# A change to a kernel

A Trainium2 kernel in raw Bass. Each change is traced through the code before it is run; then its result is given, and at the end why.

## The inputs

The reference program's inputs, by name, type and shape:

~~~text
L0_attn_hidden: float32 [4, 1024, 256]
L0_attn_Wq: float32 [256, 256]
L0_attn_Wk: float32 [256, 256]
L0_attn_Wv: float32 [256, 256]
L0_attn_Wo: float32 [256, 256]
L0_ffn_gate_w: float32 [8, 256]
L0_ffn_lb_bias: float32 [8]
L0_ffn_expert_gate_w: float32 [8, 128, 256]
L0_ffn_expert_up_w: float32 [8, 128, 256]
L0_ffn_expert_down_w: float32 [8, 256, 128]
L0_ffn_shared_gate_w: float32 [256, 256]
L0_ffn_shared_up_w: float32 [256, 256]
L0_ffn_shared_down_w: float32 [256, 256]
~~~

## The kernel

This version passes the check below. Parts that the changes do not touch are left out, as marked.

~~~python
from contextlib import ExitStack
import concourse.bass as bass
from concourse import mybir
F32 = mybir.dt.float32
F32R = mybir.dt.float32r
I32 = mybir.dt.int32
BF16 = mybir.dt.bfloat16
ALU = mybir.AluOpType
ACT = mybir.ActivationFunctionType
AX = mybir.AxisListType
P = 128
D = 256
KT = D // P
H, HD = 16, 16
WIN = 64
GT = 256
TPG = GT // P
BPG = GT // WIN
HPT = P // HD
QH = HPT // 2
E = 8
# ... lines 22 to 24 left out
K = 2
# ... lines 26 to 35 left out
def layer(nc, x, wqkvo, wgate, bias, wffn, identity, consts, out):
    T = x.shape[0]
    NT = T // P
    NG = T // GT
    GPB = 1024 // GT
    XC = 8
    NS = wffn.shape[1] - E
# ... lines 43 to 45 left out
    NW = E + NS
    at, NCONST = constants(T)
    with ExitStack() as ctx:
        def sb(name, shape, dt=F32):
            return ctx.enter_context(nc.sbuf_tensor(name, shape, dt))
        def sem(name):
            return ctx.enter_context(nc.semaphore(name))
        def f(ap):
            return ap.bitcast(F32)
# ... lines 55 to 58 left out
        wF = [sb(f"wF{a}", [P, E + NS, 6 * P], F32R) for a in range(2)]
        bd = sb("bd", [P, 2, KT, BPG, QH, WIN])
        kT = sb("kT", [P, 2, KT, BPG + 1, WIN])
        vt = sb("vt", [P, 2, TPG, H, 2 * HD])
        vm = sb("vm", [P, 2, TPG, H, 2 * HD])
# ... lines 64 to 72 stand in the diff
        qs = sb("qs", [P, KT * GT])
        oT = sb("oT", [P, 2, 2, BPG, WIN], F32R)
# ... lines 75 to 82 left out
        identf = sb("identf", [P, P])
# ... lines 84 to 90 stand in the diff
        cst = sb("cst", [P, NCONST])
        before = sb("before", [P, P], BF16)
        onesb = sb("onesb", [P, P], BF16)
# ... lines 94 to 105 stand in the diff
        counts = sb("counts", [P, 4, E])
# ... lines 107 to 112 left out
        ps = ctx.enter_context(nc.psum_tensor("ps", [P, 8, 512], F32))
        S = [ps[:, 2 * i:2 * i + 2, :] for i in range(2)]
# ... lines 115 to 129 left out
        wsum = probs[:, 1, 640:640 + E]
        few = probs[:, 1, 704:704 + E * NT].rearrange("p (e k) -> p e k", e=E)
        def const(name):
            return cst[:, at[name][0]:at[name][0] + at[name][1]]
# ... lines 134 to 139 left out
        PV, RT, BANK_A, BANK_B = 4, 5, 6, 7
# ... lines 141 to 146 left out
        s_masks, s_bd2 = sem("masks_ready"), sem("first_q_by_other_heads")
        s_w = sem("weights_loaded")
        s_id, s_const = sem("identity_loaded"), sem("constants_loaded")
        s_wf = [sem(f"ffn_weights_loaded_{i}") for i in range(2)]
# ... lines 151 to 153 left out
        s_pad = sem("padding_zeroed")
# ... lines 155 to 163 left out
        s_kp, s_k = sem("k_in_psum"), sem("k_copied")
        s_vp, s_v = sem("v_in_psum"), sem("v_copied")
        s_halo = sem("key_halo_copied")
        s_S, s_R, s_RT = sem("scores_in_psum"), sem("block_maxima"), sem("maxima_transposed")
        s_nm, s_nh, s_nl = sem("neg_max"), sem("neg_max_hi"), sem("neg_max_lo")
        s_mr = [sem("mrow_loaded_0"), sem("mrow_loaded_1")]
# ... lines 170 to 173 left out
        s_wo, s_x2 = sem("attention_out_in_psum"), sem("x2_ready")
        s_zTp, s_zTh, s_zTl = sem("zT_in_psum"), sem("zT_hi"), sem("zT_lo")
# ... lines 176 to 182 stand in the diff
        s_zin, s_ysc = [sem(f"rows_loaded_{i}") for i in range(4)], [sem(f"rows_out_{i}") for i in range(4)]
# ... lines 184 to 191 left out
        s_rt, s_cs, s_tot = sem("routing_step"), sem("column_sums"), sem("totals_in_psum")
        s_wFh, s_wFl = sem("expert_weights_hi"), sem("expert_weights_lo")
# ... lines 194 to 204 left out
        def after(eng, s, value):
            if not isinstance(value, int) or value > 0:
                eng.wait_ge(s, value)
        def weights_at(w):
            return (w + E) % NW
# ... lines 210 to 214 left out
        def sweep_tiles(eng, tile, begin=None):
# ... lines 216 to 225 left out
        with nc.Block() as block:
            @block.sync
            def _(eng):
# ... lines 229 to 236 left out
                eng.dma_start(biasb[:, :], bias.partition_broadcast(P)).then_inc(s_const, 16)
# ... lines 238 to 241 left out
                eng.wait_ge(s_w2, 16)
# ... lines 243 to 256 stand in the diff
                    dst = zT_dram[G] if isinstance(G, int) else zT_dram[bass.ds(G, 1), :, :].rearrange("o p c -> p (o c)")
                    eng.dma_start(dst, f(zT[:, :, :, :]).rearrange("p a k c -> p (a k c)")).then_inc(s_zst, 16)
                def step(g, turn, place, par, old, ahead):
                    for n in range(BPG):
                        if ahead or n < BPG - 1:
                            load_mrow(BPG * g + n + 1, (n + 1) % 2)
                        if n == 3 and 3 <= g <= NW:
                            load_weights(g - 1)
# ... lines 265 to 271 stand in the diff
                    eng.wait_ge(s_zst, 32)
# ... lines 273 to 316 left out
            def _(eng):
                count = [0]
                def chain(ins):
                    count[0] += 1
                    ins.then_inc(s_pool, 1)
                    eng.wait_ge(s_pool, count[0])
                chain(eng.memset(mhalf[:, :], -0.5))
                chain(eng.memset(epsb[:, :], EPS))
                def rstd_of(which, value):
                    eng.wait_ge(s_st[which], TPG * value)
                    eng.tensor_tensor(rstd[:, which, :], mv[:, which, :, 1], epsb[:, :], ALU.add).then_inc(s_ve[which], 1)
                    eng.wait_ge(s_ve[which], value)
# ... lines 329 to 334 stand in the diff
                        sl = maskf[lo:lo + 64, c:c + 64]
                        chain(eng.affine_select(out=sl, in_=sl, compare_op=ALU.is_ge, fill=MASKED, base=base,
                                                pattern=[[q, WIN]], channel_multiplier=-q))
                chain(eng.tensor_copy(window_mask[:, :], maskf[:, :]))
                chain(eng.memset(maskf[:, 0:64], MASKED))
                chain(eng.tensor_copy(mask_first[:, :], maskf[:, :]))
# ... lines 341 to 359 stand in the diff
                            eng.indirect_dma_start(z_slots, bass.IndirectOffsetOnAxis(ap=slot[:, c, j, t:t + 1], axis=0),
# ... lines 361 to 379 stand in the diff
                def rows_out(q8, m8, first, last):
# ... lines 381 to 392 left out
            def _(eng):
# ... lines 394 to 400 left out
                def transposes(src, out_bank, s_done):
                    for k in range(KT):
                        for t in range(TPG):
                            mm = eng.transpose(bank(out_bank)[:, k, t * P:(t + 1) * P],
                                               src[:, t, k * P:(k + 1) * P], identf[:, :])
                    mm.then_inc(s_done, 1)
# ... lines 407 to 436 stand in the diff
                        mm.then_inc(s_vp, 1)
                def scores_of(b, par, n, mask):
# ... lines 439 to 449 left out
                    mm.then_inc(s_S, 1)
                def maxima_T(b, n):
                    eng.wait_ge(s_R, b + 1)
                    if n is not None:
# ... lines 454 to 462 stand in the diff
                    eng.wait_ge(s_P, b + 1)
# ... lines 464 to 472 left out
                def pvT_of(b):
                    eng.wait_ge(s_pvc, b + 1)
                    for c in range(KT):
                        mm = eng.transpose(ps[:, PV, (KT + c) * P:(KT + c + 1) * P], pvs[:, c * P:(c + 1) * P],
                                           identf[:, :])
                    mm.then_inc(s_pvT, 1)
                def oT_of(b):
                    eng.wait_ge(s_o, b + 1)
                    eng.transpose(o_T, o[:, :], identf[:, :]).then_inc(s_oTp, 1)
# ... lines 482 to 488 stand in the diff
                                         lambda b: wA[:, b, 3, c, :], c == 0, c == 1)
                        mm.then_inc(s_wo, 1)
# ... lines 491 to 508 stand in the diff
                    eng.matmul(out[0], onesb[:, :], seen[:, :], start=False, stop=True)
                    eng.matmul(out[1], before[:, :], one[1], start=True, stop=False)
                    eng.matmul(out[1], onesb[:, :], one[0], start=False, stop=False)
                    eng.matmul(out[1], onesb[:, :], seen[:, :], start=False, stop=True).then_inc(s_cum, 1)
                def step(g, turn, place, par, old, ahead):
                    for n in range(BPG):
                        b = BPG * g + n
                        n2, par2 = (n + 1) % BPG, par if n < BPG - 1 else 1 - par
                        if ahead or n < BPG - 1:
                            if n == BPG - 1:
                                eng.wait_ge(s_bd, g + 2)
                                eng.wait_ge(s_k, g + 2)
                                eng.wait_ge(s_halo, g + 1)
                            if old or n:
# ... lines 523 to 556 stand in the diff
                    for i in range(12):
                        eng.matmul(ps[:, 2, :], mrow[:, 0, 0:P], mrow[:, 1, :], start=True, stop=True)
# ... lines 559 to 561 left out
                    q_of(0)
                    eng.wait_ge(s_wAl, 2)
# ... lines 564 to 571 stand in the diff
                    scores_of(0, 0, 0, mask_first)
                    eng.wait_ge(s_v, 1)
# ... lines 574 to 587 left out
                def down(i):
# ... lines 589 to 591 left out
                    for t in range(TPG):
                        mm = product(bank(2 + e)[:, t, :], lambda a: hh[:, e, a, t * P:(t + 1) * P],
                                     lambda b: wF[b][:, E + e, 4 * P:6 * P], True, True)
# ... lines 595 to 605 stand in the diff
# ... lines 606 to 609 left out
# ... lines 610 to 616 stand in the diff
                    logits_of(NG - 1)
                    gate_up(5)
# ... lines 619 to 625 stand in the diff
                    eng.matmul(ps[:, RT, 288:288 + E], onesb[:, :], seen[:, :], start=True, stop=True).then_inc(s_cnt, 1)
                sweep(eng, step, prologue, epilogue)
                for i in range(6, NS * GA - 2):
                    down(i)
# ... lines 630 to 638 stand in the diff
                def weights(e, a, c0, c1):
                    return wF[a][:, bass.ds(e, 1), c0:c1].rearrange("p o c -> p (o c)")
# ... lines 641 to 697 left out
            def _(eng):
                def flat(ap):
                    return ap.rearrange("p a k c -> p (a k c)")
# ... lines 701 to 715 stand in the diff
                    eng.wait_ge(s_qs, G + 1)
                def q_by_heads(G, par, heads, last=QH - 1):
                    for h in heads:
                        spread = eng.activation(bd[:, par, :, :, h, :],
                                                qs[:, :].rearrange("p (m n q) -> p m n q", m=KT, n=BPG),
                                                ACT.Copy, scale=const("quad")[:, h:h + 1])
                        if h == last:
                            spread.then_inc(s_bd, 1)
                def k_copy(G, par, at=BANK_A):
                    eng.wait_ge(s_kp, G + 1)
                    eng.copy(kT[:, par, :, 1:BPG + 1, :].rearrange("p k b c -> p k (b c)"),
                             ps[:, at, :].rearrange("p (a c) -> p a c", a=2)).then_inc(s_k, 1)
                def exp_of(b, n, first):
                    eng.wait_ge(s_M, b + 1)
                    if not (first and n < 2):
                        eng.wait_ge(s_pv, b - 1)
                    eng.activation(probs[:, n % 2, :], S[n % 2].rearrange("p a c -> p (a c)"), ACT.Exp,
                                   scale=HD ** -0.5).then_inc(s_P, 1)
                def pv_copy(b):
                    eng.wait_ge(s_pv, b + 1)
                    eng.copy(pvs[:, :], pv.rearrange("p r q -> p (r q)")).then_inc(s_pvc, 1)
                def oT_hi(b, n):
                    eng.wait_ge(s_oTp, b + 1)
                    eng.copy(oT[:, 0, :, n, :], o_T.rearrange("p (c q) -> p c q", c=2)).then_inc(s_oTh, 1)
# ... lines 740 to 743 left out
                def step(g, turn, place, par, old, ahead):
                    for n in range(BPG):
# ... lines 746 to 780 stand in the diff
# ... lines 781 to 826 left out
                def rows_hi(t, q, m):
                    eng.wait_ge(s_T, t + 1)
                    after(eng, s_g1, t - 1)
                    eng.copy(z1[:, m % 2, 0, :], ps[:, 4 + m % 2, 0:D]).then_inc(s_zh, 1)
                for i in range(6, NS * GA):
                    silu_of(i)
                    if i == NS * GA - 1:
                        rows_hi(0, 0, 0)
# ... lines 835 to 841 stand in the diff
# ... lines 842 to 874 left out
            def _(eng):
# ... lines 876 to 879 left out
                def statistics(which, G):
                    for t in range(TPG):
                        eng.bn_stats(stats[:, which, t, :], xs[:, bass.ds(TPG * G + t, 1), :].rearrange("p o d -> p (o d)")
                                     ).then_inc(s_bn[which], 1)
                    for t in range(TPG):
                        wait_apart(eng, s_bn[which], TPG * G + t + 1)
                        eng.bn_aggr(mv[:, which, t, :], stats[:, which, t, :]).then_inc(s_st[which], 1)
# ... lines 887 to 895 left out
                def maxima(b, n):
                    eng.wait_ge(s_S, b + 1)
                    eng.tensor_reduce(rmax[:, n % 2, 0:32], S[n % 2].rearrange("p a (c q) -> p (a c) q", q=32), AX.X,
                                      ALU.max, apply_transpose=True).then_inc(s_R, 1)
                def neg_max(b, n):
                    eng.wait_ge(s_RT, b + 1)
                    eng.tensor_reduce(negm[:, n % 2, :], ps[0:32, RT, 0:P].rearrange("p (g q) -> p q g", g=4), AX.X,
                                      ALU.max, negate=True).then_inc(s_nm, 1)
# ... lines 904 to 910 stand in the diff
                    eng.reciprocal(rden[:, :], pvT[:, :, HD]).then_inc(s_rc, 1)
                    eng.wait_ge(s_rc, b + 1)
                    eng.tensor_tensor(o[:, :].rearrange("p (h d) -> p h d", h=HPT), pvT[:, :, 0:HD],
                                      rden[:, :].unsqueeze(2).to_broadcast([P, HPT, HD]), ALU.mult).then_inc(s_o, 1)
# ... lines 915 to 918 left out
                def residual(G):
                    eng.wait_ge(s_wo, TPG * (G + 1))
                    for t in range(TPG):
# ... lines 922 to 930 stand in the diff
                    eng.tensor_reduce(logits[:, bass.ds(TPG * G, TPG), :],
                                      ps[:, BANK_B, 0:32].rearrange("p (t a e) -> p t e a", t=2, a=2), AX.X,
                                      ALU.add).then_inc(s_lg, 1)
                def link(ins, value):
                    ins.then_inc(s_rk, 1)
                    eng.wait_ge(s_rk, value)
                def comparisons(G):
                    lg = logits[:, bass.ds(TPG * G, TPG), :]
                    other = lg.unsqueeze(2).to_broadcast([P, TPG, E, E])
# ... lines 940 to 1018 stand in the diff
                        eng.memset(v[:, :, :, :, HD:2 * HD].rearrange("p a t h d -> p (a t h) d"), 1.0).then_inc(s_v1, 1)
                    eng.memset(kT[:, 0, :, 0, :], 0.0).then_inc(s_v1, 1)
# ... lines 1021 to 1051 left out
                def hidden_of(i):
                    eng.wait_ge(s_sg, i + 1)
                    after(eng, s_hl, i - 1)
                    e = i % NS
                    eng.tensor_tensor(hf[:, e, :], sg[:, e, :], ps[:, e, GT:2 * GT], ALU.mult).then_inc(s_hf, 1)
                def accumulate(i):
# ... lines 1058 to 1061 left out
                    eng.tensor_tensor(xg, xg, ps[:, 2 + e, :], ALU.add).then_inc(s_acc, 1)
# ... lines 1063 to 1066 left out
                def epilogue():
# ... lines 1068 to 1095 stand in the diff
                    accumulate(2)
                    hidden_of(4)
                    hidden_lo_of(4)
                    accumulate(3)
# ... lines 1100 to 1111 stand in the diff
                def link(ins):
                    count[0] += 1
                    ins.then_inc(s_rt, 1)
                    eng.wait_ge(s_rt, count[0])
                tokens, tiles, tiles_end, mean_w = (counts[:, i, :] for i in range(4))
# ... lines 1117 to 1160 left out
                                           over_tiles(const("expert")), ALU.is_equal))
# ... lines 1162 to 1282 left out
~~~

## The check

Each version is built for the chip and then run in the instruction-level simulator with its race detector on. The run must end, and the outputs must be finite and agree with the reference within bounds. A version can fail by a data race, a semaphore race, a deadlock, NaN or inf, wrong values, a read of memory that it has not written, or a refusal by the build. The simulator fills memory that was never written with NaN and refuses most reads of bytes that still belong to an earlier tile. The race detector takes semaphore waits and drains, with what follows from them, as order. Queue order serves between TensorE's matmuls and transposes, except in the row-tile case below; on another engine it does not order a compute instruction's write after an earlier compute instruction's read, whatever the distance. It also counts as data races, when nothing orders them, two engines on one PSUM bank and 32-partition quadrant, reads included; two matmuls from different row tiles of one tiling mode into one bank and quadrant; and two Pool instructions in which different Q7 cores both read or both write the same 16 partitions, the cores being counted from each operand's start partition. A wait on an engine's compute instruction covers its earlier compute instructions. Most reads of SBUF or PSUM bytes last written under another tensor's name are refused, padding included.

## Change 1, to the kernel above

~~~diff
--- before.py
+++ after.py
@@ -64,9 +64,10 @@
         probs = sb("probs", [P, 2, KT * HPT * WIN])
         wraw = probs[:, :, :].rearrange("p a c -> p (a c)")
         mrow = sb("mrow", [P, 2, HPT * WIN], F32R)
+        shift = sb("shift", [P, 2, HPT * WIN], BF16)
         rmax = sb("rmax", [P, 2, P])
         negm = sb("negm", [32, 2, 32])
-        negs = sb("negs", [2 * 32, 2, 32], F32R)
+        negs = sb("negs", [2 * 32, 2, 32], BF16)
         pvs = sb("pvs", [P, 2 * KT * WIN])
         rden = sb("rden", [P, HPT])
         o = sb("o", [P, P])
@@ -84,7 +85,7 @@
         identb = sb("identb", [P, P], BF16)
         window_mask = sb("window_mask", [P, P], BF16)
         mask_first = sb("mask_first", [P, P], BF16)
-        ones2 = sb("ones2", [P, 2, P], F32R)
+        onesf = sb("onesf", [P, P])
         logits = sb("logits", [P, NT, E])
         biasb = sb("biasb", [P, E])
         wraw_of = sb("wraw_of", [P, 2, 6 * P])
@@ -94,12 +95,11 @@
         cmp_gt, cmp_eq = sb("cmp_gt", [P, TPG, E, E]), sb("cmp_eq", [P, TPG, E, E])
         maskf = cmp_gt[:, :, :, :].rearrange("p t e f -> p (t e f)")
         rank = sb("rank", [P, TPG, E])
-        chosen = sb("chosen", [P, K, TPG, E])
+        chosen = sb("chosen", [P, 2, K, TPG, E])
         sel = sb("sel", [P, NT, E], BF16)
         seen = sb("seen", [P, E], BF16)
+        picked = sb("picked", [P, K + 1, TPG, E])
         slots = sb("slots", [P, TPG, E])
-        slot_of = sb("slot_of", [P, K, TPG, E])
-        slot_f = sb("slot_f", [P, K, TPG])
         slot = sb("slot", [P, GPB, K, TPG], I32)
         fill = sb("fill", [P, ZR])
         fill_at = sb("fill_at", [P, E], I32)
@@ -176,7 +176,8 @@
         s_lgp, s_lg = sem("logits_in_psum"), sem("logits_ready")
         s_zst = sem("zT_stored")
         s_tok = sem("tokens_numbered")
-        s_rk, s_cum, s_sl, s_ix, s_sc = (sem("ranking_step"), sem("places_in_psum"), sem("slot_step"),
+        s_pl = sem("places_step")
+        s_rk, s_cum, s_sl, s_ix, s_sc = (sem("ranking_step"), sem("places_in_psum"), sem("places_copied"),
                                          sem("slots_ready"), [sem(f"rows_scattered_{i}") for i in range(GPB)])
         s_cnt, s_fo, s_fill, s_tab, s_tw = (sem("counts_in_psum"), sem("fill_places"), sem("tiles_filled"),
                                             sem("tile_table"), sem("tile_weights"))
@@ -243,14 +244,15 @@
                 for i in range(2, XC):
                     load_x(i)
                 def load_weights(w):
-                    after(eng, s_wFl, w - 1)
+                    after(eng, s_wFl, 2 * (w - 1))
                     eng.dma_start(wraw_of[:, w % 2, :], wffn[:, weights_at(w), :]).then_inc(s_wf[w % 2], 16)
                 load_weights(0)
                 load_weights(1)
                 def load_mrow(b, pb):
-                    eng.wait_ge(s_nl, b + 1)
-                    eng.dma_start(f(mrow[0:P:32, pb, :]).rearrange("m (a c) -> m a c", c=32),
-                                  f(negs[:, pb, :])).then_inc(s_mr[pb], 16)
+                    for part, ready in enumerate((s_nh, s_nl)):
+                        eng.wait_ge(ready, b + 1)
+                        eng.dma_start(shift[32 * part:P:64, pb, :].rearrange("m (a c) -> m a c", c=32),
+                                      negs[32 * part:32 * part + 32, pb, :]).then_inc(s_mr[pb], 16)
                 def store_zt(G):
                     eng.wait_ge(s_zTl, G + 1)
                     eng.wait_ge(s_zTh, G + 1)
@@ -265,7 +267,7 @@
                         if n == 1 and old >= 2:
                             store_zt(g - 2)
                 def prologue():
-                    eng.wait_ge(s_pad, 1)
+                    eng.wait_ge(s_pad, 3)
                     load_mrow(0, 0)
                 def epilogue():
                     eng.wait_ge(s_S, BPG * NG)
@@ -329,6 +331,7 @@
                     eng.tensor_tensor(rstd[:, which, :], rstd[:, which, :], mhalf[:, :], ALU.pow).then_inc(s_rs[which], 1)
                 eng.memset(f(mrow[:, :, :]), 0.0).then_inc(s_pad, 1)
                 eng.memset(rmax[:, :, :], 0.0).then_inc(s_pad, 1)
+                eng.memset(shift[:, :, :], 0.0).then_inc(s_pad, 1)
                 chain(eng.memset(maskf[:, :], 0.0))
                 for lo in (0, 64):
                     for c, q, base in ((0, 1, -1), (64, -1, 0)):
@@ -341,19 +344,35 @@
                 rstd_of(0, 1)
                 eng.wait_ge(s_id, 16)
                 eng.tensor_copy(identb[:, :], identf[:, :]).then_inc(s_masks, 1)
-                chain(eng.memset(f(ones2[:, :, :]), 0.0))
-                for c in range(4):
-                    chain(eng.memset(f(ones2[32 * c:32 * c + 32, c % 2, :]), 1.0))
+                eng.memset(onesb[:, :], 1.0).then_inc(s_masks, 1)
+                chain(eng.memset(onesf[:, :], 1.0))
                 rstd_of(0, 2)
                 eng.wait_ge(s_const, 48)
                 chain(eng.tensor_copy(before[:, :], const("before")))
-                chain(eng.memset(onesb[:, :], 1.0))
                 chain(eng.memset(fill[:, 0:D], 0.0))
                 chain(eng.memset(fill[:, D:D + 1], 1.0 * K * T))
                 chain(eng.memset(fill[:, D + 1:D + 2], -1.0))
                 eng.memset(seen[:, :], 0.0).then_inc(s_setup, 1)
                 eng.wait_ge(s_setup, 1)
+                def places(G, c):
+                    eng.wait_ge(s_rk, 8 * (G + 1))
+                    eng.tensor_tensor(picked[:, K, :, :], chosen[:, G % 2, 0, :, :],
+                                      const("expert").unsqueeze(1).to_broadcast([P, TPG, E]), ALU.mult).then_inc(s_pl, 1)
+                    eng.wait_ge(s_sl, G + 1)
+                    eng.tensor_tensor(picked[:, 0:K, :, :], slots[:, :, :].unsqueeze(1).to_broadcast([P, K, TPG, E]),
+                                      chosen[:, G % 2, :, :, :], ALU.mult).then_inc(s_pl, 1)
+                    eng.tensor_tensor(seen[:, :], seen[:, :], sel[:, TPG * G, :], ALU.add).then_inc(s_pl, 1)
+                    eng.wait_ge(s_pl, 8 * G + 3)
+                    eng.tensor_tensor(seen[:, :], seen[:, :], sel[:, TPG * G + 1, :], ALU.add).then_inc(s_pl, 1)
+                    for n, w in ((5, 4), (6, 2), (7, 1)):
+                        eng.tensor_tensor(picked[:, :, :, 0:w], picked[:, :, :, 0:w], picked[:, :, :, w:2 * w],
+                                          ALU.add).then_inc(s_pl, 1)
+                        eng.wait_ge(s_pl, 8 * G + n)
+                    eng.tensor_copy(slot[:, c, :, :], picked[:, 0:K, :, 0]).then_inc(s_ix, 1)
+                    eng.tensor_copy(z[:, c, :, D + 1], picked[:, K, :, 0]).then_inc(s_pl, 1)
                 def scatter(G, c):
+                    places(G, c)
+                    eng.wait_ge(s_pl, 8 * (G + 1))
                     eng.wait_ge(s_ix, G + 1)
                     for t in range(TPG):
                         for j in range(K):
@@ -361,19 +380,20 @@
                                                    z[:, c, t, :], None, bounds_check=E * REGION - 1,
                                                    oob_is_err=False).then_inc(s_sc[c], 16)
                 def step(g, turn, place, par, old, ahead):
-                    if not isinstance(g, int) or g + 3 < NG:
-                        rstd_of(0, g + 4)
-                    if old == 3:
-                        if turn:
-                            eng.wait_ge(s_sc[place], 64 * turn)
-                        scatter(g - 3, (place + 1) % GPB)
+                    if g and g + 2 < NG:
+                        rstd_of(0, g + 3)
+                    if g >= GPB:
+                        scatter(g - GPB, place)
                     if old:
+                        if g > GPB:
+                            eng.wait_ge(s_sc[(g - 1) % GPB], 64 * ((g - 1) // GPB))
                         rstd_of(1, g)
                 def prologue():
                     rstd_of(0, 3)
                 def epilogue():
+                    scatter(NG - 4, 0)
+                    rstd_of(1, NG)
                     scatter(NG - 3, 1)
-                    rstd_of(1, NG)
                     scatter(NG - 2, 2)
                     scatter(NG - 1, 3)
                 sweep(eng, step, prologue, epilogue)
@@ -407,30 +427,30 @@
                 def yT_of(G):
                     eng.wait_ge(s_yz[0], TPG * (G + 1))
                     transposes(y, BANK_A, s_yTp)
-                def q_of(G, chunks=range(KT)):
-                    if 0 in chunks:
+                def q_of(G, chunks=range(KT), ks=range(KT)):
+                    if 0 in chunks and 0 in ks:
                         eng.wait_ge(s_yTl, G + 1)
                     for m in chunks:
-                        for k in range(KT):
+                        for k in ks:
                             mm = product(bank(BANK_A)[:, m, :], lambda a: wA[:, a, 0, k, m * P:(m + 1) * P],
                                          lambda b: yT[:, b, k, :], k == 0, k == KT - 1)
                     if KT - 1 in chunks:
                         mm.then_inc(s_qp, 1)
-                def k_of(G, chunks=range(KT), to=BANK_A):
-                    if 0 in chunks and to == BANK_A:
+                def k_of(G, chunks=range(KT), ks=range(KT), to=BANK_A):
+                    if 0 in chunks and 0 in ks and to == BANK_A:
                         eng.wait_ge(s_qs, G + 1)
                     for m in chunks:
-                        for k in range(KT):
+                        for k in ks:
                             mm = product(bank(to)[:, m, :], lambda a: wA[:, a, 1, k, m * P:(m + 1) * P],
                                          lambda b: yT[:, b, k, :],
                                          k == 0, k == KT - 1)
                     if KT - 1 in chunks:
                         mm.then_inc(s_kp, 1)
-                def v_of(G, tiles=range(TPG), read=s_k):
-                    if 0 in tiles:
+                def v_of(G, tiles=range(TPG), ks=range(KT), read=s_k):
+                    if 0 in tiles and 0 in ks:
                         eng.wait_ge(read, G + 1)
                     for t in tiles:
-                        for k in range(KT):
+                        for k in ks:
                             mm = product(bank(BANK_A)[:, t, :], lambda a: yT[:, a, k, t * P:(t + 1) * P],
                                          lambda b: wA[:, b, 2, k, :], k == 0, k == KT - 1)
                     if TPG - 1 in tiles:
@@ -454,9 +474,9 @@
                         eng.wait_ge(s_nm, b)
                     eng.transpose(ps[:, RT, 0:P], rmax[:, (n or 0) % 2, :], identf[:, :]).then_inc(s_RT, 1)
                 def shift_of(b, g, n):
-                    eng.wait_ge(s_mr[n % 2], 16 * (2 * g + n // 2 + 1))
+                    eng.wait_ge(s_mr[n % 2], 32 * (2 * g + n // 2 + 1))
                     for c in range(2):
-                        mm = eng.matmul(S[n % 2][:, c, :], ones2[:, c, :], mrow[:, n % 2, :],
+                        mm = eng.matmul(S[n % 2][:, c, :], onesb[64 * c:64 * c + 64, :], shift[64 * c:64 * c + 64, n % 2, :],
                                         start=False, stop=True, skip_group_check=True)
                     mm.then_inc(s_M, 1)
                 def pv_of(b, par, n, wait):
@@ -482,7 +502,7 @@
                 def wo_of(G, tiles=range(TPG)):
                     if 0 in tiles:
                         eng.wait_ge(s_oTl, BPG * (G + 1))
-                        after(eng, s_lg, G)
+                        after(eng, s_zTl, G)
                     for t in tiles:
                         for c in range(2):
                             mm = product(bank(BANK_B)[:, t, :], lambda a: oT[:, a, c, 2 * t:2 * t + 2, :].rearrange("p b q -> p (b q)"),
@@ -491,18 +511,22 @@
                 def zT_of(G, c):
                     eng.wait_ge(s_x2, TPG * (G + 1))
                     eng.wait_ge(s_yz[1], TPG * (G + 1))
+                    after(eng, s_lg, G)
                     transposes(z[:, c], BANK_B, s_zTp)
-                def logits_of(G):
-                    eng.wait_ge(s_zTl, G + 1)
-                    for t in range(TPG):
+                def logits_of(G, tiles=range(TPG)):
+                    if 0 in tiles:
+                        eng.wait_ge(s_zTl, G + 1)
+                    for t in tiles:
                         for k in range(KT):
                             for a in range(2):
                                 mm = eng.matmul(ps[:, BANK_B, 16 * t:16 * t + 16], zT[:, a, k, t * P:(t + 1) * P],
                                                 wG[:, a, k, :, :].rearrange("p a e -> p (a e)"),
                                                 start=(k == 0 and a == 0), stop=(k == KT - 1 and a == 1))
-                    mm.then_inc(s_lgp, 1)
+                    if TPG - 1 in tiles:
+                        mm.then_inc(s_lgp, 1)
                 def places_of(G):
-                    eng.wait_ge(s_rk, 10 * G + 8)
+                    eng.wait_ge(s_rk, 8 * (G + 1))
+                    after(eng, s_ix, G)
                     one = [sel[:, bass.ds(TPG * G + t, 1), :].rearrange("p o e -> p (o e)") for t in range(TPG)]
                     out = [ps[:, RT, 256 + E * t:256 + E * (t + 1)] for t in range(TPG)]
                     eng.matmul(out[0], before[:, :], one[0], start=True, stop=False)
@@ -523,34 +547,45 @@
                                 eng.wait_ge(s_P, b)
                             first = n == BPG - 1 and place == GPB - 1
                             scores_of(b + 1, par2, n2, mask_first if first else window_mask)
+                        shift_of(b, g, n)
                         if n == 1:
                             eng.wait_ge(s_v, g + 1)
                         if old or n:
                             pv_of(b - 1, 1 - par if n == 0 else par, (n - 1) % BPG, old or n > 1)
-                        if ahead and n < 3:
-                            (q_of, k_of, v_of)[n](g + 1, (0,))
+                        project = (q_of, k_of, v_of)[n] if ahead and n < BPG - 1 else None
+                        if project:
+                            project(g + 1, (0,), (0,))
+                        if n == 1 and not ahead:
+                            logits_of(g - 2)
+                        if old == 3 and n == (3 if ahead else 2):
+                            places_of(g - 3)
+                        if ahead or n < BPG - 1:
+                            if n == 0 and old == 3:
+                                eng.wait_ge(s_sl, g - 3)
+                            maxima_T(b + 1, n2)
+                        if project:
+                            project(g + 1, (0,), (1,))
+                        if n == 3 and ahead and old >= 2:
+                            eng.wait_ge(s_x2, TPG * g)
+                            logits_of(g - 2, (0,))
+                        if old or n:
+                            pvT_of(b - 1)
+                        if n == 3 and ahead and old >= 2:
+                            logits_of(g - 2, (1,))
                         if n == 3 and ahead == 2:
                             eng.wait_ge(s_v, g + 2)
                             yT_of(g + 2)
-                        if old or n:
-                            pvT_of(b - 1)
-                        if n == 1 and old == 3:
-                            eng.wait_ge(s_sl, 5 * (g - 3) + 1)
-                        if ahead or n < BPG - 1:
-                            maxima_T(b + 1, n2)
-                        shift_of(b, g, n)
+                        if project:
+                            project(g + 1, (1,))
+                        if n == 1 and not ahead:
+                            eng.wait_ge(s_lg, g - 1)
                         if n in (1, 2) and old:
                             wo_of(g - 1, (n - 1,))
-                        if ahead and n < 3:
-                            (q_of, k_of, v_of)[n](g + 1, (1,))
+                        if n == 0 and old >= 2:
+                            zT_of(g - 2, (place - 2) % GPB)
                         if old or n:
                             oT_of(b - 1)
-                        if n == 0 and old >= 2:
-                            logits_of(g - 2)
-                        if n == 0 and old == 3:
-                            eng.wait_ge(s_nm, b + 2)
-                            places_of(g - 3)
-                        if n == 3 and old:
+                        if n == 3 and not ahead:
                             zT_of(g - 1, (place - 1) % GPB)
                 def prologue():
                     eng.wait_ge(s_pad, 1)
@@ -564,8 +599,7 @@
                     k_of(0, to=BANK_B)
                     eng.wait_ge(s_wAl, 3)
                     v_of(0, read=s_qs)
-                    eng.wait_ge(s_masks, 1)
-                    eng.wait_ge(s_pad, 2)
+                    eng.wait_ge(s_masks, 2)
                     eng.wait_ge(s_bd, 1)
                     eng.wait_ge(s_bd2, 2)
                     eng.wait_ge(s_k, 1)
@@ -595,11 +629,12 @@
                     mm.then_inc(s_yd, 1)
                 def epilogue():
                     pv_of(BPG * NG - 1, 1, BPG - 1, True)
-                    eng.wait_ge(s_wFl, NW)
+                    eng.wait_ge(s_wFl, 2 * NW)
                     gate_up(0)
                     pvT_of(BPG * NG - 1)
                     logits_of(NG - 2)
                     eng.wait_ge(s_nm, BPG * NG)
+                    eng.wait_ge(s_sl, NG - 3)
                     places_of(NG - 3)
                     gate_up(1)
                     oT_of(BPG * NG - 1)
@@ -610,7 +645,6 @@
                     gate_up(3)
                     zT_of(NG - 1, GPB - 1)
                     down(2)
-                    eng.wait_ge(s_ix, NG - 2)
                     places_of(NG - 2)
                     gate_up(4)
                     down(3)
@@ -619,7 +653,6 @@
                     down(4)
                     gate_up(6)
                     down(5)
-                    eng.wait_ge(s_ix, NG - 1)
                     places_of(NG - 1)
                     gate_up(7)
                     eng.wait_ge(s_ix, NG)
@@ -630,9 +663,7 @@
                     gate_up(i + 2)
                     if i == 11:
                         eng.wait_ge(s_cs, 1)
-                        for c in range(2):
-                            mm = eng.matmul(ps[:, BANK_B, 0:E], f(ones2[:, c, :]), wsum, start=c == 0, stop=c == 1)
-                        mm.then_inc(s_tot, 1)
+                        eng.matmul(ps[:, BANK_B, 0:E], onesf[:, :], wsum, start=True, stop=True).then_inc(s_tot, 1)
                 expert_regs = [eng.alloc_register(f"expert_{m}") for m in range(8)]
                 def experts_of(first, half):
                     eng.load(expert_regs[4 * half:4 * half + 4], tile_ei[0:1, bass.ds(first, 4)])
@@ -701,15 +732,17 @@
                 def hi_of(dst, src_bank, s_in, s_out, G):
                     eng.wait_ge(s_in, G + 1)
                     eng.copy(dst, ps[:, src_bank, :].rearrange("p (a c) -> p a c", a=2)).then_inc(s_out, 1)
-                def v_copy(G, par):
+                def v_copy(G, par, parts=(0, 1, 2, 3)):
                     if isinstance(G, int) and G == 0:
                         eng.wait_ge(s_v1, 4)
                     eng.wait_ge(s_vp, G + 1)
                     src = ps[:, BANK_A, :].rearrange("p (t h d) -> p t h d", t=TPG, d=HD)
-                    eng.copy(vt[:, par, :, :, 0:HD], src)
-                    eng.copy(vm[64:P, par, :, :, 0:HD], src[0:64])
-                    eng.copy(vm[0:64, par, 1, :, 0:HD], src[64:P, 0])
-                    eng.copy(vm[0:64, 1 - par, 0, :, 0:HD], src[64:P, 1]).then_inc(s_v, 1)
+                    if 0 in parts:
+                        eng.copy(vt[:, par, :, :, 0:HD], src)
+                    if 1 in parts:
+                        eng.copy(vm[64:P, par, :, :, 0:HD], src[0:64])
+                        eng.copy(vm[0:64, par, 1, :, 0:HD], src[64:P, 0])
+                        eng.copy(vm[0:64, 1 - par, 0, :, 0:HD], src[64:P, 1]).then_inc(s_v, 1)
                 def q_copy(G):
                     eng.wait_ge(s_qp, G + 1)
                     eng.copy(qs[:, :], ps[:, BANK_A, :]).then_inc(s_qs, 1)
@@ -746,35 +779,36 @@
                         if old == 0 and n == 0:
                             eng.wait_ge(s_wAl, 4)
                         b = BPG * g + n
+                        exp_of(b, n, old == 0)
+                        if old or n:
+                            pv_copy(b - 1)
+                        if n == 0 and ahead:
+                            q_copy(g + 1)
                         if n == 0 and old >= 2:
                             zT_hi(g - 2, old >= 3)
-                        if old or n:
-                            pv_copy(b - 1)
                         if n == 1 and ahead:
-                            eng.wait_ge(s_k, g + 1)
-                            eng.copy(kT[:, 1 - par, :, 0, :], kT[:, par, :, BPG, :]).then_inc(s_halo, 1)
-                            q_by_heads(g + 1, 1 - par, (2,))
+                            q_by_heads(g + 1, 1 - par, (1, 2))
+                            k_copy(g + 1, 1 - par)
+                        if n == 2 and ahead:
+                            v_copy(g + 1, 1 - par, (0,))
+                        if n == 3 and 2 <= g < NW + 2:
+                            w = g - 2
+                            eng.wait_ge(s_wf[w % 2], 16 * (w // 2 + 1))
+                            eng.copy(wF[0][:, weights_at(w), :], wraw_of[:, w % 2, :]).then_inc(s_wFh, 1)
                         if n == 3 and ahead == 2:
                             hi_of(yT[:, 0, :, :], BANK_A, s_yTp, s_yTh, g + 2)
-                        exp_of(b, n, old == 0)
-                        if n == 0 and ahead:
-                            q_copy(g + 1)
-                        if n == 1 and ahead:
-                            k_copy(g + 1, 1 - par)
                         if old or n:
                             if n in (1, 3) and old:
                                 eng.wait_ge(s_wo, TPG * (g - 1) + (n + 1) // 2)
                             oT_hi(b - 1, (n - 1) % BPG)
                         if n == 0 and ahead:
-                            q_by_heads(g + 1, 1 - par, (0, 1))
+                            q_by_heads(g + 1, 1 - par, (0,))
                         if n == 1 and ahead:
                             q_by_heads(g + 1, 1 - par, (3,))
+                            eng.wait_ge(s_k, g + 1)
+                            eng.copy(kT[:, 1 - par, :, 0, :], kT[:, par, :, BPG, :]).then_inc(s_halo, 1)
                         if n == 2 and ahead:
-                            v_copy(g + 1, 1 - par)
-                        if n == 3 and 2 <= g < NW + 2:
-                            w = g - 2
-                            eng.wait_ge(s_wf[w % 2], 16 * (w // 2 + 1))
-                            eng.copy(wF[0][:, weights_at(w), :], wraw_of[:, w % 2, :]).then_inc(s_wFh, 1)
+                            v_copy(g + 1, 1 - par, (1, 2, 3))
                 def prologue():
                     def weights_hi(w):
                         eng.copy(wA[:, 0, w, :, :].rearrange("p k c -> p (k c)"),
@@ -835,7 +869,7 @@
                         rows_hi(1, 0, 1)
                     hidden_hi_of(i)
                     if i == 6:
-                        eng.wait_ge(s_rk, 10 * NG)
+                        eng.wait_ge(s_rk, 8 * NG)
                         eng.activation(esc, logits[:, :, :], ACT.Sigmoid).then_inc(s_esc, 1)
                 eng.wait_ge(s_wo, TPG * NG)
                 eng.wait_ge(s_zst, 16 * NG)
@@ -904,7 +938,7 @@
                     eng.wait_ge(s_nm, b + 1)
                     eng.tensor_copy(negs[0:32, n % 2, :], negm[:, n % 2, :]).then_inc(s_nh, 1)
                     eng.wait_ge(s_nh, b + 1)
-                    eng.tensor_tensor(negs[32:64, n % 2, :], negm[:, n % 2, :], f(negs[0:32, n % 2, :]),
+                    eng.tensor_tensor(negs[32:64, n % 2, :], negm[:, n % 2, :], negs[0:32, n % 2, :],
                                       ALU.subtract).then_inc(s_nl, 1)
                 def o_of(b):
                     eng.wait_ge(s_pvT, b + 1)
@@ -922,9 +956,10 @@
                         xt = xs[:, TPG * G + t, :]
                         eng.tensor_tensor(xt, xt, ps[:, BANK_B, t * D:(t + 1) * D], ALU.add).then_inc(s_x2, 1)
                     eng.wait_ge(s_x2, TPG * (G + 1))
-                def split_weights(w):
+                def split_weights(w, half):
                     eng.wait_ge(s_wFh, w + 1)
-                    eng.tensor_tensor(wF[1][:, weights_at(w), :], wraw_of[:, w % 2, :], f(wF[0][:, weights_at(w), :]),
+                    c = slice(3 * P * half, 3 * P * (half + 1))
+                    eng.tensor_tensor(wF[1][:, weights_at(w), c], wraw_of[:, w % 2, c], f(wF[0][:, weights_at(w), c]),
                                       ALU.subtract).then_inc(s_wFl, 1)
                 def logits_add(G):
                     eng.wait_ge(s_lgp, G + 1)
@@ -940,79 +975,72 @@
                     own = lg.unsqueeze(3).to_broadcast([P, TPG, E, E])
                     lower = const("lower").rearrange("p (e f) -> p e f", e=E).unsqueeze(1).to_broadcast([P, TPG, E, E])
                     eng.wait_ge(s_lg, G + 1)
-                    link(eng.tensor_tensor(lg, lg, biasb[:, :].unsqueeze(1).to_broadcast([P, TPG, E]), ALU.add), 10 * G + 1)
+                    link(eng.tensor_tensor(lg, lg, biasb[:, :].unsqueeze(1).to_broadcast([P, TPG, E]), ALU.add), 8 * G + 1)
                     eng.tensor_tensor(cmp_gt[:, :, :, :], other, own, ALU.is_gt).then_inc(s_rk, 1)
-                    link(eng.tensor_tensor(cmp_eq[:, :, :, :], other, own, ALU.is_equal), 10 * G + 3)
-                    link(eng.tensor_tensor(cmp_eq[:, :, :, :], cmp_eq[:, :, :, :], lower, ALU.mult), 10 * G + 4)
+                    link(eng.tensor_tensor(cmp_eq[:, :, :, :], other, own, ALU.is_equal), 8 * G + 3)
+                    link(eng.tensor_tensor(cmp_eq[:, :, :, :], cmp_eq[:, :, :, :], lower, ALU.mult), 8 * G + 4)
                 def ranks(G):
-                    link(eng.tensor_tensor(cmp_gt[:, :, :, :], cmp_gt[:, :, :, :], cmp_eq[:, :, :, :], ALU.add), 10 * G + 5)
-                    link(eng.tensor_reduce(rank[:, :, :], cmp_gt[:, :, :, :], AX.X, ALU.add), 10 * G + 6)
+                    link(eng.tensor_tensor(cmp_gt[:, :, :, :], cmp_gt[:, :, :, :], cmp_eq[:, :, :, :], ALU.add), 8 * G + 5)
+                    link(eng.tensor_reduce(rank[:, :, :], cmp_gt[:, :, :, :], AX.X, ALU.add), 8 * G + 6)
+                    after(eng, s_ix, G - 1)
                     eng.tensor_scalar(sel[:, bass.ds(TPG * G, TPG), :], rank[:, :, :], 1.0 * K, None,
                                       ALU.is_lt).then_inc(s_rk, 1)
-                    eng.tensor_tensor(chosen[:, :, :, :], rank[:, :, :].unsqueeze(1).to_broadcast([P, K, TPG, E]),
+                    eng.tensor_tensor(chosen[:, G % 2, :, :, :], rank[:, :, :].unsqueeze(1).to_broadcast([P, K, TPG, E]),
                                       const("choice").unsqueeze(2).unsqueeze(3).to_broadcast([P, K, TPG, E]),
                                       ALU.is_equal).then_inc(s_rk, 1)
-                def first_expert(G, c):
-                    eng.wait_ge(s_rk, 10 * G + 8)
-                    link(eng.tensor_tensor(cmp_gt[:, :, 0, :], chosen[:, 0, :, :],
-                                           const("expert").unsqueeze(1).to_broadcast([P, TPG, E]), ALU.mult), 10 * G + 9)
-                    link(eng.tensor_reduce(z[:, c, :, D + 1], cmp_gt[:, :, 0, :], AX.X, ALU.add), 10 * G + 10)
                 def places_copy(G):
                     eng.wait_ge(s_cum, G + 1)
+                    after(eng, s_ix, G)
                     eng.tensor_tensor(slots[:, :, :], ps[:, RT, 256:256 + TPG * E].rearrange("p (t e) -> p t e", e=E),
                                       const("region").unsqueeze(1).to_broadcast([P, TPG, E]), ALU.add).then_inc(s_sl, 1)
-                def places(G, c):
-                    eng.tensor_tensor(seen[:, :], seen[:, :], sel[:, bass.ds(TPG * G, 1), :].rearrange("p o e -> p (o e)"),
-                                      ALU.add).then_inc(s_sl, 1)
-                    eng.wait_ge(s_sl, 5 * G + 2)
-                    eng.tensor_tensor(slot_of[:, :, :, :], slots[:, :, :].unsqueeze(1).to_broadcast([P, K, TPG, E]),
-                                      chosen[:, :, :, :], ALU.mult).then_inc(s_sl, 1)
-                    eng.tensor_tensor(seen[:, :], seen[:, :], sel[:, bass.ds(TPG * G + 1, 1), :].rearrange("p o e -> p (o e)"),
-                                      ALU.add).then_inc(s_sl, 1)
-                    eng.wait_ge(s_sl, 5 * G + 4)
-                    eng.tensor_reduce(slot_f[:, :, :], slot_of[:, :, :, :], AX.X, ALU.add).then_inc(s_sl, 1)
-                    eng.wait_ge(s_sl, 5 * G + 5)
-                    eng.tensor_copy(slot[:, c, :, :], slot_f[:, :, :]).then_inc(s_ix, 1)
                 def step(g, turn, place, par, old, ahead):
                     for n in range(BPG):
                         b = BPG * g + n
                         n2 = (n + 1) % BPG
+                        if n == 0 and old == 3 and g > 3:
+                            places_copy(g - 4)
+                        if ahead or n < BPG - 1:
+                            maxima(b + 1, n2)
+                        if n == 0 and old >= 2:
+                            normalise(1, g - 2, (place - 2) % GPB)
+                        if ahead or n < BPG - 1:
+                            neg_max(b + 1, n2)
+                        if n == 1 and not ahead:
+                            logits_add(g - 2)
+                        if old or n:
+                            o_of(b - 1)
+                        if n == 0 and ahead == 2:
+                            normalise(0, g + 2)
                         if n == 0 and old >= 2:
                             lo_of(zT[:, 1, :, :], zT[:, 0, :, :], BANK_B, s_zTh, s_zTl, g - 2)
-                        if ahead or n < BPG - 1:
-                            maxima(b + 1, n2)
-                        if n == 0 and ahead == 2:
-                            normalise(0, g + 2)
-                        if n == 1 and old >= 2:
-                            logits_add(g - 2)
                         if n == 1 and old == 3:
-                            places_copy(g - 3)
-                            places(g - 3, (place + 1) % GPB)
-                        if n == 3 and old:
-                            normalise(1, g - 1, (place - 1) % GPB)
-                        if old or n:
-                            o_of(b - 1)
-                        if ahead or n < BPG - 1:
-                            neg_max(b + 1, n2)
-                        if n == 0 and g + 3 < NG:
+                            comparisons(g - 3)
+                        if n == 2 and not ahead:
+                            comparisons(g - 2)
+                            ranks(g - 2)
+                        if n == 2 and old:
+                            residual(g - 1)
+                        if n == 3 and g + 3 < NG:
                             for c in range(2, XC) if old == 1 else ():
                                 eng.wait_ge(s_x[c], 16)
                             statistics(0, g + 3)
-                        if n == 1 and old >= 2:
-                            comparisons(g - 2)
-                        if n == 2 and old:
-                            residual(g - 1)
-                            statistics(1, g - 1)
                         if n == 3 and ahead == 2:
                             lo_of(yT[:, 1, :, :], yT[:, 0, :, :], BANK_A, s_yTh, s_yTl, g + 2)
+                        if n == 3 and not ahead:
+                            places_copy(g - 3)
+                            normalise(1, g - 1, (place - 1) % GPB)
                         if old or n:
                             oT_lo(b - 1, (n - 1) % BPG)
-                        if n == 0 and old == 3:
-                            first_expert(g - 3, (place + 1) % GPB)
-                        if n == 1 and old >= 2:
-                            ranks(g - 2)
+                        if n == 0 and 4 <= g < NW + 4:
+                            split_weights(g - 4, 1)
+                        if n == 1 and old == 3:
+                            ranks(g - 3)
+                        if n == 2 and old:
+                            statistics(1, g - 1)
+                        if n == 3 and ahead and old >= 2:
+                            logits_add(g - 2)
                         if n == 3 and 3 <= g < NW + 3:
-                            split_weights(g - 3)
+                            split_weights(g - 3, 0)
                 def prologue():
                     eng.memset(vm[:, :, :, :, 0:HD].rearrange("p a t h d -> p (a t h) d"), 0.0).then_inc(s_v1, 1)
                     for v in (vt, vm):
@@ -1068,28 +1096,24 @@
                     def zT_lo(G):
                         lo_of(zT[:, 1, :, :], zT[:, 0, :, :], BANK_B, s_zTh, s_zTl, G)
                     zT_lo(NG - 2)
-                    first_expert(NG - 3, 1)
                     o_of(BPG * NG - 1)
                     logits_add(NG - 2)
                     places_copy(NG - 3)
                     hidden_of(0)
                     oT_lo(BPG * NG - 1, BPG - 1)
-                    places(NG - 3, 1)
                     hidden_lo_of(0)
+                    hidden_of(1)
                     comparisons(NG - 2)
-                    hidden_of(1)
                     residual(NG - 1)
                     statistics(1, NG - 1)
                     hidden_lo_of(1)
                     ranks(NG - 2)
                     accumulate(0)
                     hidden_of(2)
-                    first_expert(NG - 2, 2)
                     normalise(1, NG - 1, 3)
                     hidden_lo_of(2)
                     accumulate(1)
                     places_copy(NG - 2)
-                    places(NG - 2, 2)
                     hidden_of(3)
                     zT_lo(NG - 1)
                     hidden_lo_of(3)
@@ -1100,12 +1124,10 @@
                     logits_add(NG - 1)
                     comparisons(NG - 1)
                     ranks(NG - 1)
-                    first_expert(NG - 1, 3)
                     hidden_of(5)
                     hidden_lo_of(5)
                     accumulate(4)
                     places_copy(NG - 1)
-                    places(NG - 1, 3)
                     hidden_of(6)
                 sweep(eng, step, prologue, epilogue)
                 count = [0]
~~~

### Trace

1. Hunks in order:
 - Buffers: new bf16 `shift`, bf16 `negs`, `onesf` for `ones2`, doubled `chosen`, `picked` for `slot_of`/`slot_f`.
 - Semaphores: new `s_pl`.
 - Sync: `load_weights` threshold doubled, `load_mrow` becomes two DMAs, pad wait is 3.
 - Pool: memset of `shift`, `onesb` moved earlier, new `places`, a new scatter schedule and moved `s_sc` waits.
 - PE: projections split by `ks`, `shift_of` on 64-row slices, logits, places and zT reordered.
 - ACT: exp, copies and `v_copy` reordered.
 - DVE: `s_rk` goes from 10 to 8 per group, weights are split in halves, first_expert and places removed.
 - Epilogues change to match.

2. Shift layout. `shift[32 * part:P:64]` takes hi in rows 0 and 64, lo in rows 32 and 96. Each row gets 16*32=512 values. `shift_of` with c=0 contracts rows 0..63 (hi row 0, lo row 32); c=1 contracts rows 64..127. These are the right halves. The other rows are zeroed by the third pad memset, and sync waits `s_pad` 3. The two row tiles write different banks, `S[n%2][:, 0]` and `S[n%2][:, 1]`. A bf16 residual error in the shift is common to a query's keys and cancels in the softmax.

3. Does a count on `s_mr` mix loads? Each load adds 32. Block b=4g+n waits 32*(2g+n//2+1), the full sum. The load for b+2 needs neg_max(b+2), which needs PE's `maxima_T(b+2)`, issued after `shift_of(b+1)`. Its semaphore covers the earlier matmuls and their DMA waits. That also protects `negs` and `shift` from overwrite.

4. The removed PE wait `s_pad` 2 guarded `rmax`. `s_masks` 2 is raised by Pool's later `onesb` memset, and a wait on it covers the earlier memset of `rmax`. `onesb` is ready for the shift too. `onesf` sums all 128 partitions once, as the two `ones2` matmuls did.

5. Can `load_weights` hang? At sync step g, n=3, w=g-1 needs `s_wFl` 2(g-2). Half 0 of weight g-3 comes at DVE step g, n=3; half 1 at step g+1, n=0. At that point sync has already issued `load_mrow(4(g+1))`, which is all PE needs for block n=0. `load_mrow(4(g+1)+1)` is not needed before DVE's split. No cycle. The passing range `g < NW + 3` and a turn of four groups, with NS=2, point to NG=16. The last half comes at g=13, giving 20=2*NW.

6. Pool `places`, G=0: picked[K] makes s_pl 1, picked[0:K] 2, seen 3, wait 3, seen 4, tree adds 5, 6, 7 with waits, z copy 8. The scatter waits 8 and `s_ix` 1. G=1 repeats from 8. The picked columns fold 8 to 4 to 2 to 1 correctly.

7. RT bank. PE `places_of(g-3)` at n=3 follows `shift_of(b)`, which implies neg_max(b) has finished. DVE `places_copy(g-3)` comes at step g+1, n=0, after `s_cum`, and PE's next `maxima_T` waits `s_sl` g-2 there. In the last step, DVE's neg_max has already waited for that step's last transpose before `places_copy(NG-4)`, and PE's epilogue waits `s_sl` NG-3. `places_of(NG-2)` waits `s_ix` NG-2, which follows places_copy(NG-3). Closed.

8. `chosen` alternates by G%2. `ranks(G)` waits `s_ix` G-1, which covers Pool's reads for G-2. `slots` is rewritten after `s_ix` G, and `seen` is read by PE before `s_cum`. For g=15, `ranks(12)` and `ranks(13)` need at most `s_ix` 12, supplied by Pool's `places(11)`, whose `s_sl` 12 came at n=0. No deadlock.

9. BANK_B. Logits wait `s_x2` 2g after the wo reads. zT waits `s_lg` G. wo waits `s_zTl`. In the last step PE waits `s_lg` g-1 before wo. Closed.

10. Who protects z[c] and slot[c] from the scatter DMAs still reading them? `normalise(1, G, G%4)` overwrites z after `rstd_of(1, G+1)`. The old step waited `s_sc[place], 64 * turn`; at g=15 that was `s_sc[3]` 192, covering group 11 before the epilogue's `rstd_of(1, 16)`.

11. New step: `if g > GPB: eng.wait_ge(s_sc[(g - 1) % GPB], 64 * ((g - 1) // GPB))`, then `rstd_of(1, g)`. At g=5 this is s_sc[0] 64: scatter(0) complete before group 4 reuses buffer 0. At g=8: s_sc[3] 64, scatter(3). At g=15: s_sc[2] 192, scatter(10), before group 14 reuses buffer 2. All correct.

12. Last trip: group 15 uses buffer 3, last scattered by group 11. `scatter(11, 3)` is issued at Pool step 15, because g-GPB=11 and place=3. The matching wait, `s_sc[3]` 192, would belong to g=16, which is the epilogue. The epilogue reads `scatter(NG - 4, 0)`, `rstd_of(1, NG)`, `scatter(NG - 3, 1)`, with no `s_sc` wait. `scatter`, with the waits in `places`, waits only `s_rk`, `s_sl`, `s_pl` and `s_ix`, which count DVE's and Pool's compute. Pool's last wait naming s_sc[3] is at g=12, value 128, covering scatter(7).

13. Could another path order scatter(11)? PE and DVE are linked through `s_ix`, which rises before those DMAs are issued. Scatter(12) behind it on the same queue gives nothing here: by the Trainium skill's DMA page the ordering a kernel author has is the completion semaphore, and no engine waits for scatter(12)'s full count before group 15's `normalise`. The `normalise` body is left out; the visible protocol placed this guard on Pool ahead of rstd. So DVE's `normalise(1, NG - 1, 3)` writes z[:, 3] with nothing printed that orders it after the four reads of z[:, 3, t] by scatter(11). Pool's `places(15, 3)` likewise rewrites `slot[:, 3]` and z[:, 3, :, D+1], slot being the offsets those DMAs use.

14. Weighing: layouts, counts and bank order close. The lost epilogue wait leaves an unordered write after a DMA read on every schedule, which a race detector following semaphores reports even if the bytes happen to survive. The forecast is a data race on `z` buffer 3 near the end of the sweep.

Verdict before the run: it fails with a data race (chance of passing: 7 in 100).

### Result

The version failed with a data race.

~~~text
RaceCondition: Single-core race (core 0)
WRITE(z) without proper synchronization with prior op READ(z) that updates rows_scattered_3 to 160, but this WRITE only waited on rows_scattered_3 >= 128. The prior op is SDMA packets on SWDGE queue 0 (qPoolDynamic) engines 0,1,2,3,4,5,6,7,8,9,10,11,12,13,14,15 (#45 on engine 0).
Prior Instruction I-1739 :  PL DMACopy out=[dt.float32@z_slots_set:[[258, 33920], [1, 258]]] in=[dt.float32@z_set+1548:[[2064, 128], [1, 258]], dt.int32@slot_set+14:[[16, 128], [1, 1]], R[Pool_val_33791_1737]] queue=qPoolDynamic mode=Copy oob_is_err=False cce_op=AluOpType.bypass single_packet=False ant_dge_precooked=False  update:S[rows_scattered_3]+=16
Current Instruction I-13906 : DVE TensorScalarPtr wait:S[rstd_1_ready]>=16 out=[dt.float32@z_set+1548:[[2064, 128], [1, 256]]] in=[dt.float32@xs_set+7680:[[8192, 128], [1, 256]], dt.float32@mv_set+4:[[8, 128], [1, 1]], dt.float32@rstd_set+2:[[4, 128], [1, 1]]] op0=AluOpType.subtract reverse0=False op1=AluOpType.mult reverse1=False apply_transpose=False is_tensor_scalar_addr=False is_scalar_tensor_tensor=False is_tensor_tensor_scan=False negate_second_output=False  update:S[z_ready]++1
~~~

## Trying a fix

Steps 12 and 13 found this fault. I-1739 is scatter(11, 3)'s second DMA, t=0 and j=1, raising `rows_scattered_3` from 128 to 160; I-13906 is `normalise(1, NG - 1, 3)`. The epilogue lacks `s_sc[3]` 192 before `rstd_of(1, NG)`, ahead also of `places(15, 3)`.

~~~diff
--- before.py
+++ after.py
@@ -393,4 +393,5 @@
                 def epilogue():
                     scatter(NG - 4, 0)
+                    eng.wait_ge(s_sc[(NG - 1) % GPB], 64 * ((NG - 1) // GPB))
                     rstd_of(1, NG)
                     scatter(NG - 3, 1)
~~~

With NG=16 the new line waits for `s_sc[3]` 192, the total of groups 3, 7 and 11, before the rstd that releases `normalise`. All those DMAs are already issued, so the wait cannot deadlock. Groups 12, 13 and 14 are covered by the waits at g=13, 14 and 15. What remains is a fault in the later epilogue or the left-out code that this race stopped the run from reaching; the printed counts there close, so a pass is likely. Chance of passing: 88 in 100.

The patched version passed the check.

The run confirms that this one wait closes the race, and no later fault showed in the simulator; the patched version was not run on a chip. It cures the fault and keeps the whole change. Pool's epilogue gives up running past group 11's unfinished scatter. The wait could also stand before `scatter(NG - 4, 0)`. In the cause, "raising `rows_scattered_3` from 128 to 160" is false of one DMA: each adds 16, so the second goes from 144 to 160.

## Why change 1 failed

The rule that decides, from the Trainium skill's DMA page, is that only the full completion count shows a DMA is done. Before the change, the wait at g=15 for `s_sc[place]` at 64 * `turn` gave Pool that count ahead of `rstd_of(1, NG)`, and `s_rs[1]` carried the order to DVE. On a chip the scatter could send overwritten rows. Nothing bounds its delay, though whether it would in practice is not run.

The trace in hindsight. The forecast was right, and step 12 decided it. Step 5 inferred NG=16 from the weight range and the turn length, which is a guess; the message's `xs_set` row of 8192=32*256 gives 32 tiles and settles it, and `rstd_1_ready` 16 with the xs offset 7680=30*256, tile 30, places the write in group 15, the last. Step 13 left open the omitted `normalise` body; the message shows its write waiting on `rstd_1_ready`, with `rows_scattered_3` known only to 128, so no hidden guard covered group 11. The second hazard named there, `places(15, 3)` rewriting `slot[:, 3]` and z's last column, comes from the same missing wait. The patched version does not have it, because Pool itself waits for 192 first.

To carry over. When a buffer-reuse wait in a pipelined loop is moved or re-indexed, list which reuse each trip guards and check that the reuse released in the epilogue is still ordered after a wait for the DMA's full count, whether that wait stands in the epilogue or earlier.
